# A change to a kernel

A Trainium2 kernel in raw Bass. Each change is traced through the code before it is run; then its result is given, and at the end why.

## The inputs

From the reference program:

~~~python
kernel_name = 'mk_decoder_preln_d2_seqx_r8_11ed19'
~~~

The reference program's inputs, by name, type and shape:

~~~text
x: float32 [8, 256, 128]
ctx_1024: float32 [8, 256, 128]
L0_attn_Wp: float32 [128, 384]
L0_attn_bp: float32 [384]
L0_attn_Wu: float32 [128, 128]
L0_attn_bu: float32 [128]
L0_attn_Wo: float32 [128, 128]
L0_attn_bo: float32 [128]
L0_xattn_igate_kernel: float32 [384, 4]
L0_xattn_igate_bias: float32 [4]
L0_xattn_fgate_kernel: float32 [384, 4]
L0_xattn_fgate_bias: float32 [4]
L0_xattn_rms_scale: float32 [32]
L0_ffn_waff: float32 [8, 128]
L0_ffn_W1: float32 [8, 128, 512]
L0_ffn_b1: float32 [8, 512]
L0_ffn_W2: float32 [8, 512, 128]
L0_ffn_b2: float32 [8, 128]
L0_ffn_affinity_threshold: float32 []
L1_attn_Wg: float32 [128, 128]
L1_attn_bg: float32 [128]
L1_attn_Wv: float32 [128, 128]
L1_attn_bv: float32 [128]
L1_attn_Wd: float32 [128, 128]
L1_attn_bd: float32 [128]
L1_xattn_wq: float32 [128, 128]
L1_xattn_wk: float32 [128, 128]
L1_xattn_wv: float32 [128, 128]
L1_xattn_wo: float32 [128, 128]
L1_ffn_w12: float32 [8, 512, 128]
L1_ffn_w3: float32 [8, 128, 256]
L1_ffn_gate_w: float32 [8, 128]
~~~

## The kernel

This version passes the check below. Parts that the changes do not touch are left out, as marked.

~~~python
from contextlib import ExitStack
import numpy as np
import concourse.bass as bass
from concourse import mybir
F32 = mybir.dt.float32
BF16 = mybir.dt.bfloat16
I32 = mybir.dt.int32
ALU = mybir.AluOpType
ACT = mybir.ActivationFunctionType
AX = mybir.AxisListType
B, S, D = 8, 256, 128
P = 128
T = B * S // P
C = 4
CT = T // C
CW = CT * P
BC = CW // S
NH = 4
HD = D // NH
R = B * NH
E = 8
# ... lines 22 to 25 left out
NP = B * NA
CUT = 2 * P + P
QG = P // AD
OW = 32
HW = 64
OG = P // OW
SETS = -(-NP // 3)
SLOTS = NP // OG
RING = 3
AHEAD = 4
NEG = -1.0e30
LN_EPS = 1e-5
COLS = {}
C_SLOTS = T + E - 1
C_GROUPS = -(-C_SLOTS // CT)
C_ZERO = C_SLOTS * P
TOP = 2
PARTS = (range(0, T - 2 * CT), range(T - 2 * CT, T - CT), range(T - CT, T))
SLOT_DELAY = 2
F_SLOTS = [TOP * len(part) + E - 1 for part in PARTS]
F_GROUPS = [-(-n // CT) for n in F_SLOTS]
FIRST_SLOT = [sum(F_SLOTS[:p]) for p in range(len(PARTS) + 1)]
FIRST_GROUP = [sum(F_GROUPS[:p]) for p in range(len(PARTS) + 1)]
MAX_SLOTS = max([C_SLOTS] + F_SLOTS)
def _pack_columns():
# ... lines 51 to 57 stand in the diff
NCOLS = _pack_columns()
CONST = {"ident": (0, P), "neg_ji": (P, P), "neg_ij": (2 * P, P), "before": (3 * P, 2 * S), "after": (3 * P + 2 * S, 2 * S),
         "earlier": (3 * P + 4 * S, P), "tile_sizes": (4 * P + 4 * S, T),
         "slot": (4 * P + 4 * S + T, MAX_SLOTS), "spare": (4 * P + 4 * S + T + MAX_SLOTS, T)}
NCONST = CONST["spare"][0] + T
def build(nc, x, ctx_in, ctxT_in, small_in, const_in, wp_in, wu_in, wo_in, w1_in, w2_in, lw_in, aw_in, sel_in, w12_in, w3_in, out):
    es = ExitStack()
    with es:
        def sb(name, shape, dt=F32):
            return es.enter_context(nc.sbuf_tensor(name, shape, dt))
        def sem(name):
            return es.enter_context(nc.semaphore(name))
        X = sb("X", [P, T, D])
        XN = sb("XN", [P, T, D])
        XNT = [sb(f"XNT{i}", [P, T * P]) for i in range(2)]
        small = sb("small", [P, NCOLS])
        const = sb("const", [P, NCONST])
        ctxT = sb("ctxT", [P, T * P])
        ones = sb("ones", [P, P])
        ident_b = sb("ident_b", [P, P], BF16)
        neg_ji_b = sb("neg_ji_b", [P, P], BF16)
        neg_ij_b = sb("neg_ij_b", [P, P], BF16)
        wp = sb("wp", [P, 3 * D])
# ... lines 81 to 97 left out
        zpad = sb("zpad", [P, 2, 68 * B])
        gkv = sb("gkv", [P, 8])
        sel_room = sb("sel_room", [P, R * P])
        sel = sel_room[0:3 * R, 0:R * P // 2].bitcast(BF16).rearrange("p (r m) -> p r m", m=P)
        gp = sb("gp", [3 * R, S], BF16)
        g_part = sb("g_part", [R, S], BF16)
        g_i = sb("g_i", [R, S])
        g_f = sb("g_f", [R, S])
        g_n = sb("g_n", [R, S])
        g_l = sb("g_l", [R, S])
        g_e = sb("g_e", [R, S])
        g_cs = sb("g_cs", [R, S])
        g_b = sb("g_b", [R, S])
        g_g = sb("g_g", [R, S])
        g_m = sb("g_m", [R, S])
        bT = sb("bT", [P, 2, 2, R])
        v_room = sb("v_room", [P, 2 * NP * (AD + 1) + OW])
        vaug = v_room[:, 0:T * NH * (HD + 1)].rearrange("p (t h d) -> p t h d", t=T, h=NH)
        score_room = sb("score_room", [P, RING * 3 * CUT])
        cT = score_room[:, 0:2 * NH * CUT].rearrange("p (n c) -> p n c", n=2 * NH)
        hn = sb("hn", [P, 2 * NH])
        hr = sb("hr", [P, 2 * NH])
        hh = sb("hh", [P, 2 * NH, HD])
        hq = sb("hq", [P, 2 * NH, HD])
        hv = sb("hv", [P, 2 * NH])
        hv2 = sb("hv2", [P, 2 * NH])
        rms1 = sb("rms1", [P, HD])
# ... lines 125 to 129 left out
        dec = h_room[:, 0:3 * CUT].rearrange("p (n c) -> p n c", n=3)
        OB = h_room[:, 3 * CUT:3 * CUT + 2 * S]
# ... lines 132 to 179 left out
        yg = XNT[1][:].rearrange("p (n c) -> p n c", n=C)
        v_tm = h_room[:, 4 * CW:8 * CW].rearrange("p (b i d) -> p b i d", i=2, d=D)
        first_max_of = sb("first_max_of", [P, RING * OG * OW])
        pT = score_room[:].rearrange("p (v r c) -> p v r c", v=RING, r=3)
        orec = sb("orec", [P, 2, OG])
        Os = sb("Os", [P, 2, 2 * NA, AD])
        Otm = sb("Otm", [P, 2, 2, D])
        OT = sb("OT", [P, 2, 2 * P])
        w12 = scan_room[:, 0:4, :].rearrange("p a (n c) -> p (a n) c", n=2)
        w3 = ctxT[:].rearrange("p (e k d) -> p e k d", e=E, k=GH)
        f_p2 = sb("f_p2", [P, T])
        f_xg = [XNT[1][:].rearrange("p (t d) -> p t d", d=P), h_room[:, T * P:].rearrange("p (t d) -> p t d", d=P),
                w_room[:, 0:2 * T * P].rearrange("p (t d) -> p t d", d=P)]
        f_hS = h_room[:, 8 * P:8 * P + 4 * GH * P].rearrange("p (n k c) -> p n k c", n=2, k=2 * GH)
        f_xgT = sel_room[:, 0:2 * CW].rearrange("p (n c) -> p n c", n=2)
        w12_now = sel_room[:, 2 * CW:4 * CW].rearrange("p (n f) -> p n f", n=2)
        f_yg = sel_room[:, 4 * CW:8 * CW].rearrange("p (n c) -> p n c", n=4)
        f_back_rows = w_room[:, E * FK * P:].rearrange("p (j t d) -> p j t d", j=TOP, d=P)
        f_m2 = sb("f_m2", [P, T])
        f_z = sb("f_z", [P, T])
        f_e = sb("f_e", [P, T])
        f_p = sb("f_p", [P, T])
# ... lines 202 to 207 stand in the diff
        psum = es.enter_context(nc.psum_tensor("bank", [P, 8 * 512], F32))
        ps = [psum[:, i * 512:(i + 1) * 512] for i in range(8)]
        def banks(first, n):
            return psum[:, first * 512:(first + n) * 512].rearrange("p (r c) -> p r c", c=512)
        v_d = nc.dram_tensor("v_rows", (B, 2, P, D), F32, kind="Internal").ap()
        o_d = nc.dram_tensor("o_rows", (T, P, D), F32, kind="Internal").ap()
        xg_d = nc.dram_tensor("slot_rows", ((C_SLOTS + T) * P, D), F32, kind="Internal").ap()
        y_d = nc.dram_tensor("slot_outputs", ((C_SLOTS + 1) * P, D), F32, kind="Internal").ap()
        f_xg_d = [nc.dram_tensor(f"part_rows{h}", (F_SLOTS[h] * P, D), F32, kind="Internal").ap() for h in range(len(PARTS))]
        f_y_d = [nc.dram_tensor(f"part_outputs{h}", (F_SLOTS[h] * P, D), F32, kind="Internal").ap() for h in range(len(PARTS))]
        def problems(rows):
            return rows.rearrange("i p (g d) -> (i p g) d", d=AD).rearrange("(n p) d -> p n d", p=P)
        def col(name):
            a, w = COLS[name]
            return small[:, a:a + w]
        def cst(name):
            a, w = CONST[name]
            return const[:, a:a + w]
        ident = cst("ident")
        s_x = [sem(f"s_x{k}") for k in range(2)]
        s_small = sem("s_small")
        s_ident = sem("s_ident")
        s_const = sem("s_const")
        s_wa = sem("s_wa")
        s_ctxT = sem("s_ctxT")
# ... lines 233 to 240 left out
        pool_seq = sem("pool_seq")
        act_seq = sem("act_seq")
        var_ready = sem("var_ready")
        rstd_ready = sem("rstd_ready")
        pow_asked = sem("pow_asked")
        pow_done = sem("pow_done")
        xn_ready = sem("xn_ready")
        xnt_turned = sem("xnt_turned")
        xnt_ready = sem("xnt_ready")
        a_proj = sem("a_proj")
        a_gate = sem("a_gate")
        a_drive = sem("a_drive")
        a_pow = sem("a_pow")
        a_shrink = sem("a_shrink")
        a_decay = sem("a_decay")
        a_scan = sem("a_scan")
        a_out = sem("a_out")
        a_add = sem("a_add")
        a_bias = sem("a_bias")
        pool_const = sem("pool_const")
        b_gates = sem("b_gates")
        b_pad = sem("b_pad")
        b_exp = sem("b_exp")
# ... lines 264 to 269 stand in the diff
        b_pv = sem("b_pv")
        b_ov = sem("b_ov")
        b_ot = sem("b_ot")
        b_num = sem("b_num")
        c_sq = sem("c_sq")
        c_gb = sem("c_gb")
        c_num = sem("c_num")
        c_wn = sem("c_wn")
        c_wsum = sem("c_wsum")
        c_wsq = sem("c_wsq")
        c_sum = sem("c_sum")
        c_mean = sem("c_mean")
        c_z = sem("c_z")
        c_sig = sem("c_sig")
        c_oh = sem("c_oh")
        c_turn = sem("c_turn")
        c_turned = sem("c_turned")
        c_row = sem("c_row")
        c_cnt = sem("c_cnt")
        c_nd = sem("c_nd")
        c_g0 = sem("c_g0")
        c_g0c = sem("c_g0c")
        c_base = sem("c_base")
# ... lines 293 to 361 left out
        DECAY_BANK, SCORE_BANK = (2, 3, 0), (4, 5, 1)
# ... lines 363 to 377 left out
        def batch_at(step, offset):
            for b in range(B):
# ... lines 380 to 440 left out
        def _(sp):
            def load_x(k, tiles):
                sp.dma_start(X[:, tiles, :], x.rearrange("(t p) d -> p t d", p=P)[:, tiles, :]).then_inc(s_x[k], 16)
            load_x(0, slice(0, CT))
# ... lines 445 to 447 left out
            load_x(1, slice(CT, T))
            sp.dma_start(wo[:], wo_in).then_inc(s_wa, 16)
            sp.dma_start(const[:, P:], const_in[:, P:]).then_inc(s_const, 16)
            sp.dma_start(ctxT[:], ctxT_in).then_inc(s_ctxT, 16)
            sp.dma_start(aw[:], aw_in).then_inc(s_aw, 16)
            sp.dma_start(sel_room[0:3 * R, 0:R * P // 2], sel_in).then_inc(s_sel, 16)
            for h in range(NH):
                sp.dma_start(vaug[:, :, h, 0:HD],
                             ctx_in.rearrange("(t p) (h d) -> p t h d", p=P, h=NH)[:, :, h, :]).then_inc(s_ctx, 16)
# ... lines 457 to 466 left out
            for b in range(B):
# ... lines 468 to 473 left out
            sp.wait_ge(e_kvd, 16 * B)
            for b in range(B):
# ... lines 476 to 495 left out
            for b in range(B):
                if b == B - 1:
# ... lines 498 to 512 left out
            rows = out.rearrange("(t p) d -> p t d", p=P)
            for c in range(C):
                sp.wait_ge(f_acc, c + 1)
                sp.dma_start(rows[:, c * CT:(c + 1) * CT, :], X[:, c * CT:(c + 1) * CT, :]).then_inc(s_out, 16)
            sp.wait_ge(s_out, 16 * C)
        @block.gpsimd
        def _(pool):
            pool.memset(ones[:], 1.0)
            pool.memset(power[:, 0:1], -0.5)
            pool.memset(power[:, 1:2], 0.5).then_inc(pool_seq, 1)
# ... lines 523 to 526 left out
            pool.memset(v_room[:, T * NH * (HD + 1):T * NH * (HD + 1) + HW], 0.0)
            pool.memset(vaug[:, :, :, HD:HD + 1], 1.0).then_inc(pool_const, 1)
# ... lines 529 to 534 left out
            pool.wait_ge(pool_seq, 1)
            pool.wait_ge(s_small, 16)
            pow_count = [0]
            def scale_and_offset(c):
                ln_count[0] += 1
                pow_count[0] += 1
                pool.wait_ge(var_ready, ln_count[0])
                t0, t1 = c * CT, (c + 1) * CT
                pool.tensor_tensor(rstd[:, t0:t1], vareps[:, t0:t1], power[:, 0:1].to_broadcast([P, CT]), ALU.pow).then_inc(a_pow, 1)
                pool.wait_ge(a_pow, pow_count[0])
                pool.tensor_tensor(offset[:, t0:t1], neg_mean[:, t0:t1], rstd[:, t0:t1], ALU.mult).then_inc(rstd_ready, 1)
            for c in range(C):
                scale_and_offset(c)
            for c in range(C):
                pool.wait_ge(xn_ready, c + 1)
                if c < 2:
                    pool.wait_ge(s_x[c], 16)
                ch = X[:, c * CT:(c + 1) * CT, :]
                pool.tensor_tensor(ch, ch, col("bo").unsqueeze(1).to_broadcast([P, CT, D]), ALU.add).then_inc(a_bias, 1)
            pool.tensor_tensor(gkv[:], col("gk"), col("gv"), ALU.add).then_inc(pool_seq, 1)
            pool.wait_ge(pool_seq, 2)
            for n, g in enumerate((col("gq"), gkv[:])):
                z = zpad[:, n, :].rearrange("p (b s) -> p b s", s=68)
                for k in range(2):
                    last = pool.tensor_copy(z[:, :, 32 * k:32 * k + 4],
                                            g[:, 4 * k:4 * k + 4].unsqueeze(1).to_broadcast([P, B, 4]))
# ... lines 561 to 569 stand in the diff
                pool.tensor_tensor(hv[:], hv2[:], power[:, 0:1].to_broadcast([P, 2 * NH]), ALU.pow).then_inc(pow_done, 1)
            for c in range(EARLY, C):
                rstd_of(c)
            pool.wait_ge(c_sq, T)
            pool.tensor_tensor(xnm[:], xsq[:], power[:, 1:2].to_broadcast([P, T]), ALU.pow).then_inc(pow_done, 1)
            pool.wait_ge(c_zero, 32)
            pool.wait_ge(c_rows, 1)
            for t in range(T):
                pool.indirect_dma_start(out=xg_d, out_offset=bass.IndirectOffsetOnAxis(ap=to_row[:, t:t + 1], axis=0),
                                        in_=XN[:, t, :], in_offset=None).then_inc(c_sent, 16)
            pool.memset(v_room[:, 2 * NP * (AD + 1):], 0.0)
            pool.memset(Va[:, :, AD:AD + 1], 1.0).then_inc(e_fill, 1)
            for g in range(C_GROUPS):
                pool.wait_ge(slot_stored[g], 16)
            def fetch_tokens(c, which):
                for t in which:
                    t += c * CT
                    pool.indirect_dma_start(out=XN[:, t, :], out_offset=None, in_=y_d,
                                            in_offset=bass.IndirectOffsetOnAxis(ap=from_row[:, t:t + 1], axis=0)).then_inc(token_back[c], 16)
            fetch_tokens(0, range(CT))
            for c in range(C):
                if c + 1 < C:
                    fetch_tokens(c + 1, range(CT - 1))
# ... lines 593 to 600 left out
            for step in range(LAST):
# ... lines 602 to 611 left out
                for i in range(T):
                    h = part_at(step, AT_SEND + i)
                    if h is not None and i < len(PARTS[h]):
# ... lines 615 to 618 left out
                        for j in range(TOP):
                            pool.indirect_dma_start(out=f_xg_d[h], out_offset=bass.IndirectOffsetOnAxis(ap=f_rows[:, j, t:t + 1], axis=0),
                                                    in_=XN[:, t, :], in_offset=None).then_inc(f_sent[h], 16)
# ... lines 622 to 629 left out
        def _(act):
            act.dma_start(small[:], small_in).then_inc(s_small, 16)
            ln_count = [0]
            def copy_xnt(layer):
                def one(c):
                    n = ln_count[0]
                    act.wait_ge(xnt_turned, n + 1)
# ... lines 637 to 639 left out
            def apply_norm(c):
                ln_applied[0] += 1
                act.wait_ge(rstd_ready, ln_applied[0])
                for t in range(c * CT, (c + 1) * CT):
                    last = act.activation(XN[:, t, :], X[:, t, :], ACT.Identity, bias=offset[:, t:t + 1], scale=rstd[:, t:t + 1])
                last.then_inc(xn_ready, 1)
            def copy_front(layer, c):
                act.wait_ge(xnt_turned, layer * C + c + 1)
                act.activation(XNT[layer][:, c * CW:(c + 1) * CW], A_TURN[:], ACT.Copy).then_inc(xnt_ready, 1)
            def a_sigmoid(c):
# ... lines 650 to 652 left out
                act.activation(gate[:, c % 2, :], ps[A_BANK[c % 2][0]][:], ACT.Sigmoid, bias=col("bw")).then_inc(a_gate, 1)
            def a_tanh(c):
                act.wait_ge(a_proj, 3 * c + 2)
                act.activation(tnh[:, c % 2, :], ps[A_BANK[c % 2][1]][:], ACT.Tanh, bias=col("bk")).then_inc(a_gate, 1)
# ... lines 657 to 660 left out
            act.wait_ge(pool_seq, 1)
# ... lines 662 to 692 left out
            for b in range(B // 2):
# ... lines 694 to 696 left out
            for b in range(B // 2, B):
                copy_keys_values(b)
            act.wait_ge(b_turn, 1)
            act.activation(bT[:], ps[2][:, 0:4 * R], ACT.Copy).then_inc(b_turned, 1)
# ... lines 701 to 707 left out
            def next_layer(c):
                cp(c)
                for t in range(c * CT, (c + 1) * CT):
                    act.activation(sqj[:], XN[:, t, :], ACT.Square, accum_out=xsq[:, t:t + 1]).then_inc(c_sq, 1)
                    act.wait_ge(c_sq, t + 1)
            for r in range(R):
                b, h = divmod(r, NH)
                act.wait_ge(b_sc, r + 1)
                if r >= 3:
                    act.wait_ge(b_ct, r - 2)
                if r % NH == 2 and r > NH:
                    copy_values(r // NH - 1)
                act.activation(dec[:, r % 3, 0:S], ps[DECAY_BANK[r % 3]][:, 0:S], ACT.Exp, bias=bT[:, 0, 0, r:r + 1])
                act.activation(dec[:, r % 3, S:CUT], ps[DECAY_BANK[r % 3]][:, S:CUT], ACT.Exp,
                               bias=bT[:, 0, 1, r:r + 1]).then_inc(b_dec, 1)
            copy_values(B - 1)
# ... lines 724 to 755 left out
            def spread(bank, c, q):
                return (bank[:].rearrange("p (g m t) -> p m t g", g=4, t=NA),
                        slice(BC * NA // OG * c, BC * NA // OG * (c + 1)), slice(4 * q, 4 * q + 4))
            def copy_keys(k):
# ... lines 760 to 762 left out
                slots = slice(BC * NA // OG * c, BC * NA // OG * (c + 1))
                act.activation(KT[:, slots, :].rearrange("p m (t g) -> p m t g", g=QG)[:, :, :, parts], src,
                               ACT.Identity, bias=col("one_row")).then_inc(e_ktc, 1)
            for k in range(KEYS_FIRST):
                copy_keys(k)
            def d_apply(c):
                act.wait_ge(rstd_ready, D_AT[3, c] + 1)
                act.wait_ge(c_acc, c + 1)
                for t in range(c * CT, (c + 1) * CT):
                    last = act.activation(XN[:, t, :], X[:, t, :], ACT.Identity, bias=offset[:, t:t + 1], scale=rstd[:, t:t + 1])
                last.then_inc(d_xn, 1)
            def d_copy(layer, c):
                act.wait_ge(xnt_turned, D_AT[layer, c] + 1)
                act.activation(XNT[layer % 2][:, c * CW:(c + 1) * CW], ps[(layer - 3) * 3][:], ACT.Copy).then_inc(xnt_ready, 1)
            def d_gates(c):
                if c >= 2:
                    act.wait_ge(d_scan, c - 1)
                for k, (dst, func, bias) in enumerate(((gate, ACT.Sigmoid, "bg"), (tnh, ACT.Tanh, "bv"), (state, ACT.Sigmoid, "bd"))):
                    act.wait_ge(d_proj, 3 * c + k + 1)
                    act.activation(dst[:, c % 2, :], ps[2 + k][:], func, bias=col(bias)).then_inc(d_act, 1)
# ... lines 783 to 800 left out
            for step in range(LAST):
                v = set_at(step, AT_J)
                if v is not None:
# ... lines 804 to 807 left out
                    act.activation(pT[:, v % RING, 0:n, :], banks(3, n)[:, :, 0:CUT], ACT.Exp, scale=-float(AD) ** -0.5).then_inc(e_p, 1)
# ... lines 809 to 841 left out
                if h is not None:
                    part = slice(PARTS[h].start, PARTS[h].stop)
# ... lines 844 to 854 left out
        def _(pe):
            ln_count = [0]
            def turn_xn(c):
# ... lines 858 to 861 left out
                for i in range(CT):
                    last = pe.transpose(ps[n % 2][:, i * P:(i + 1) * P], XN[:, c * CT + i, :], ident)
                last.then_inc(xnt_turned, 1)
                ln_count[0] += 1
            pe.wait_ge(s_ident, 16)
            def turn_front(layer, c):
# ... lines 868 to 871 left out
                for i in range(CT):
                    last = pe.transpose(A_TURN[:, i * P:(i + 1) * P], XN[:, c * CT + i, :], ident)
                last.then_inc(xnt_turned, 1)
# ... lines 875 to 893 left out
            def ctx_gates(c):
                if c == 0:
                    pe.wait_ge(b_pad, 1)
                    pe.wait_ge(s_ctxT, 16)
                    pe.wait_ge(a_gate, 2 * C - 3)
                for b in range(BC * c, BC * (c + 1)):
                    pe.matmul(ps[G_BANK][0:2 * R, 0:S], zpad[:, 1, b * 64:b * 64 + 64], ctxT[:, b * S:(b + 1) * S], start=(b == 0), stop=False)
            def x_gates(c):
                pe.wait_ge(xnt_ready, C + c + 1)
                for b in range(BC * c, BC * (c + 1)):
                    last = pe.matmul(ps[G_BANK][0:2 * R, 0:S], zpad[:, 0, b * 64:b * 64 + 64], XNT[1][:, b * S:(b + 1) * S],
                                     start=False, stop=(b == B - 1))
                last.then_inc(b_gates, 1)
            def keys_values(b):
# ... lines 908 to 913 left out
                for i in range(2):
                    t = 2 * b + i
                    last = pe.matmul(ps[KV_BANK[b % 4]][:, i * D:(i + 1) * D], ctxT[:, t * P:(t + 1) * P], awv, start=True, stop=True)
# ... lines 917 to 933 left out
                ctx_gates(c)
            x_gates(1)
            pe.wait_ge(c_wsq, 1)
            pe.wait_ge(a_drive, C)
            pe.matmul(ps[7][:, 0:E], ones[:], wsq[:], start=True, stop=True).then_inc(c_wn, 1)
            keys_values(0)
            keys_values(1)
            turn_front(1, 2)
            keys_values(2)
            x_gates(2)
            keys_values(3)
            turn_front(1, 3)
            x_gates(3)
            for b in range(B // 2, B):
                keys_values(b)
            ln_count[0] = 2 * C
            xt = XNT[1]
            pe.wait_ge(b_dve, 2)
            pe.wait_ge(b_exp, 2)
            for n, src in enumerate((g_b, g_e)):
                for i in range(2):
                    at = (2 * n + i) * R
                    last = pe.transpose(ps[2][:, at:at + R], src[:, i * P:(i + 1) * P], ident[0:R, 0:R])
# ... lines 957 to 964 stand in the diff
                    pe.wait_ge(e_kvc, B)
                    pe.wait_ge(s_sel, 16)
                    pe.wait_ge(b_dve, 3)
                if r >= 3:
                    pe.wait_ge(b_dec, r - 2)
                    pe.wait_ge(b_ct, r - 2)
                dk, sk = ps[DECAY_BANK[r % 3]], ps[SCORE_BANK[r % 3]]
                pe.matmul(dk[:, 0:S], sel[:, r, :], gp[:], start=True, stop=False)
# ... lines 973 to 980 stand in the diff
                    pe.wait_ge(s_ctx, 16 * NH)
                    pe.wait_ge(pool_const, 1)
                else:
                    pe.wait_ge(b_ov, b)
                for q in range(2):
                    for i in range(2):
                        for f in range(2):
                            h = 2 * q + f
                            at = ((2 * b + i) * NH + h) * (HD + 1)
                            last = pe.matmul(ps[6][HW * f:HW * (f + 1), q * S + i * P:(q + 1) * S], v_room[:, at:at + HW],
                                             cT[:, (NH * b + h) % (2 * NH), i * S:CUT if i else S], start=(i == 0), stop=(i == 1))
                last.then_inc(b_pv, 1)
            def b_turn_values(b):
                pe.wait_ge(b_ov, b + 1)
                if b >= 1:
                    pe.wait_ge(b_num, 2 * b - 1)
                for n in range(4):
                    last = pe.transpose(ps[7][:, n * P:(n + 1) * P], OB[:, n * P:(n + 1) * P], ident)
                last.then_inc(b_ot, 1)
            for r in range(R):
                b_scores(r)
                if r % NH == 1 and r > NH:
                    b_values(r // NH - 1)
                if r % NH == 3 and r > NH:
                    b_turn_values(r // NH - 1)
            b_values(B - 1)
            b_turn_values(B - 1)
            xt = XNT[0]
            for c in range(C):
                if c == 0:
                    pe.wait_ge(b_dec, R)
                    pe.wait_ge(b_ct, R)
                turn_xn(c)
                pe.wait_ge(xnt_ready, 2 * C + c + 1)
                for t in range(c * CT, (c + 1) * CT):
                    last = pe.matmul(ps[2][:, t * E:(t + 1) * E], xt[:, t * P:(t + 1) * P], col("waffT"), start=True, stop=True)
# ... lines 1017 to 1052 left out
            for c in range(C):
# ... lines 1054 to 1056 left out
                for i in range(CT):
# ... lines 1058 to 1060 left out
                    last = pe.matmul(o, ones[0:E, :], col("b2")[0:E, :], start=False, stop=True)
# ... lines 1062 to 1098 left out
            def d_turn_norm(layer, c):
# ... lines 1100 to 1108 left out
                for i in range(CT):
                    last = pe.transpose(ps[(layer - 3) * 3][:, i * P:(i + 1) * P], XN[:, c * CT + i, :], ident)
                last.then_inc(xnt_turned, 1)
# ... lines 1112 to 1131 left out
            def keys(k):
# ... lines 1133 to 1135 left out
                by_head(awk, ctxT, c, q, ps[6 + k % 2]).then_inc(e_kt, 1)
            for k in range(KEYS_FIRST):
                keys(k)
# ... lines 1139 to 1150 left out
            def place_of(n):
                m, j = divmod(n, OG)
                return m, slice(OW * j, OW * (j + 1)), QT[m // 16][:, m % 16, :]
            def first_pass(u):
# ... lines 1155 to 1161 left out
                for n in problems_of(u):
                    m, rows, q = place_of(n)
                    pe.matmul(ps[n % 3][:, P:CUT], q[rows, P:S], KT[rows, m, :], start=False, stop=True, skip_group_check=True)
                for n in problems_of(u):
                    m, rows, q = place_of(n)
                    last = pe.matmul(ps[n % 3][:, 0:P], q[rows, 0:P], KT[rows, m, 0:P], start=False, stop=True, skip_group_check=True)
                last.then_inc(e_i, 1)
            pe.wait_ge(s_lw, 16)
            for c in range(C):
# ... lines 1171 to 1173 left out
                if c < C - 1:
                    for i in range(2):
                        keys(KEYS_FIRST + 2 * c + i)
# ... lines 1177 to 1187 left out
            pe.wait_ge(e_va, 16 * B)
# ... lines 1189 to 1194 left out
            for step in range(LAST):
# ... lines 1196 to 1202 left out
                if v is not None:
# ... lines 1204 to 1206 left out
                    for n in problems_of(v):
                        m, rows, q = place_of(n)
                        pe.matmul(ps[3 + n % 3][:, 0:S], KT[rows, m, 0:P], QM[rows, m % AHEAD, :], start=True, stop=True)
                    for n in problems_of(v):
                        m, rows, q = place_of(n)
                        last = pe.matmul(ps[3 + n % 3][:, S:CUT], KT[rows, m, P:S], QM[rows, m % AHEAD, P:S], start=True, stop=True)
                    last.then_inc(e_j, 1)
                m = slot_at(step, AT_PV)
                if m is not None:
                    f = next_fill("pv", m)
                    pe.wait_ge(e_causal, last_set(m) + 1)
                    for i in range(2):
                        for j in range(OG):
# ... lines 1220 to 1222 left out
                            last = pe.matmul(o, w, pT[:, n // 3 % RING, n % 3, i * S:CUT if i else S], start=(i == 0), stop=(i == 1))
# ... lines 1224 to 1246 left out
                if c is not None:
                    f = next_fill("norm", c)
                    pe.wait_ge(xn_ready, 4 * C + 2 + c + 1)
                    for i in range(CT):
                        last = pe.transpose(fill_bank(f)[:, i * P:(i + 1) * P], XN[:, c * CT + i, :], ident)
                    last.then_inc(e_turn, 1)
                c = chunk_at(step, AT_GATE)
                if c is not None:
                    f = next_fill("gate", c)
                    wait_read(pe, fill_of["norm", c])
                    for i in range(CT):
                        t = c * CT + i
                        last = pe.matmul(fill_bank(f)[:, i * E:(i + 1) * E], XNT[0][:, t * P:(t + 1) * P], col("gateT"), start=True, stop=True)
# ... lines 1260 to 1269 left out
                if turn is not None:
# ... lines 1271 to 1273 left out
                    rows = slot_rows_of(h, g)
                    t0, t1 = group_tiles(h, g)
                    for i in range(t1 - t0):
                        last = pe.transpose(fill_bank(f)[:, i * P:(i + 1) * P], rows[:, i, :], ident)
# ... lines 1278 to 1311 left out
        def _(dve):
# ... lines 1313 to 1328 left out
            def tile_apply(c, i):
# ... lines 1330 to 1333 left out
                last = dve.tensor_scalar(XN[:, t, :], X[:, t, :], mv[:, t, 0:1], rstd[:, t:t + 1], ALU.subtract, ALU.mult)
# ... lines 1335 to 1346 left out
            def a_inputs(c):
# ... lines 1348 to 1351 left out
                dve.scalar_tensor_tensor(out=drive[:, k, :], in0=ps[A_BANK[k][2]][:], scalar=col("bu"), in1=gate[:, k, :],
                                         op0=ALU.add, op1=ALU.mult).then_inc(a_drive, 1)
                dve.wait_ge(a_gate, 2 * c + 2)
                dve.scalar_tensor_tensor(out=decay[:, k, :], in0=tnh[:, k, :], scalar=-1.0, in1=gate[:, k, :],
                                         op0=ALU.add, op1=ALU.mult).then_inc(a_shrink, 1)
            def a_scan_chunk(c):
# ... lines 1358 to 1362 left out
                for b in range(BC):
                    sl = slice(b * S, (b + 1) * S)
                    last = dve.tensor_tensor_scan(state[:, k, sl], decay[:, k, sl], drive[:, k, sl], 0.0, ALU.mult, ALU.add)
                last.then_inc(a_scan, 1)
            def front_stats(c):
# ... lines 1368 to 1372 left out
                dve.tensor_scalar(neg_mean[:, t0:t1], mv[:, t0:t1, 0], -1.0, None, ALU.mult)
# ... lines 1374 to 1392 left out
            dve.tensor_tensor(wsq[:], col("waffT"), col("waffT"), ALU.mult).then_inc(c_wsq, 1)
            a_residual(C - 1)
            front_stats(C - 1)
            dve.tensor_scalar(rms1[:], col("rms"), 1.0, None, ALU.add)
# ... lines 1397 to 1403 left out
            gb = col("gbias")
            link(dve.tensor_scalar(g_f[:], ps[G_BANK][R:2 * R, 0:S], gb[R:2 * R, :], None, ALU.add))
            dve.scalar_tensor_tensor(out=g_n[:], in0=g_f[:], scalar=-1.0, in1=g_f[:], op0=ALU.mult, op1=ALU.min).then_inc(b_dve, 1)
            dve.tensor_scalar(g_l[:], g_f[:], 0.0, None, ALU.min)
            link(dve.tensor_scalar(g_i[:], ps[G_BANK][0:R, 0:S], gb[0:R, :], None, ALU.add))
# ... lines 1409 to 1412 left out
            link(dve.tensor_tensor_scan(g_cs[:], ones[0:R, 0:1].to_broadcast([R, S]), g_l[:], 0.0, ALU.mult, ALU.add))
# ... lines 1414 to 1416 left out
            link(dve.tensor_copy(gp[0:R, :], g_g[:]))
            link(dve.tensor_tensor(g_l[:], g_g[:], gp[0:R, :], ALU.subtract))
            link(dve.tensor_copy(g_part[:], g_l[:]))
            dve.tensor_copy(gp[R:2 * R, :], g_part[:])
            link(dve.tensor_tensor(g_f[:], g_l[:], g_part[:], ALU.subtract))
            dve.tensor_copy(gp[2 * R:3 * R, :], g_f[:]).then_inc(b_dve, 1)
            dve.wait_ge(c_wn, 1)
            dve.tensor_copy(wsum[:], ps[7][:, 0:E]).then_inc(c_wsum, 1)
            def b_divide(b):
                o = ps[7][:].rearrange("p (n d) -> p n d", d=HW)
                dve.wait_ge(b_ot, b + 1)
                em = bT[:, 1, :, NH * b:NH * b + NH].rearrange("p i (q f) -> p q i f", q=2)
                link(dve.tensor_tensor(hn[:].rearrange("p (q i f) -> p q i f", q=2, i=2),
                                       o[:, :, HD].rearrange("p (q i f) -> p q i f", q=2, i=2), em, ALU.max))
                link(dve.tensor_scalar(hn[:], hn[:], 1e-6, None, ALU.add))
                link(dve.reciprocal(hr[:], hn[:]))
                dve.tensor_tensor(hh[:], o[:, :, 0:HD], hr[:].unsqueeze(2).to_broadcast([P, 2 * NH, HD]), ALU.mult).then_inc(b_num, 1)
                dve.wait_ge(b_num, 2 * b + 1)
                link(dve.tensor_tensor(hq[:], hh[:], hh[:], ALU.mult))
                link(dve.tensor_reduce(hv[:], hq[:], AX.X, ALU.add))
                dve.tensor_scalar(hv2[:], hv[:], 1.0 / HD, 1e-6, ALU.mult, ALU.add).then_inc(pow_asked, 1)
            def b_norm(b):
                dve.wait_ge(pow_done, b + 1)
                link(dve.tensor_tensor(hq[:], hh[:], hv[:].unsqueeze(2).to_broadcast([P, 2 * NH, HD]), ALU.mult))
                link(dve.tensor_tensor(hh[:], hq[:], rms1[:].unsqueeze(1).to_broadcast([P, 2 * NH, HD]), ALU.mult))
                xx = X[:, 2 * b:2 * b + 2, :].rearrange("p i (q w) -> p q i w", q=2)
                dve.tensor_tensor(xx, xx, hh[:].rearrange("p (q i f) d -> p q i (f d)", q=2, i=2), ALU.add).then_inc(b_num, 1)
            for r in range(R):
                b, h = divmod(r, NH)
                dve.wait_ge(b_dec, r + 1)
                if r >= 2 * NH:
                    dve.wait_ge(b_pv, b - 1)
                dve.scalar_tensor_tensor(out=cT[:, r % (2 * NH), :], in0=ps[SCORE_BANK[r % 3]][:, 0:CUT], scalar=float(HD) ** -0.5,
                                         in1=dec[:, r % 3, :], op0=ALU.mult, op1=ALU.mult).then_inc(b_ct, 1)
                if h == 1 and b >= 2:
                    b_norm(b - 2)
                for c in range(EARLY):
                    k = r - (NH * (BC * c + 3) + 1)
                    if k == 0:
                        dve.wait_ge(b_num, 2 * BC * (c + 1))
                    if k in (0, 1):
                        tile_stats(c * CT + 2 * k, c * CT + 2 * k + 2)
                    if k == 2:
                        chunk_variance(c)
                    if 4 <= k < 4 + CT:
                        if c == 0 and k == 4:
                            dve.wait_ge(e_kvd, 16 * B)
                        tile_apply(c, k - 4)
                if h == 3 and b >= 1:
                    b_divide(b - 1)
            b_norm(B - 2)
# ... lines 1468 to 1473 stand in the diff
            dve.wait_ge(pow_done, B + 1)
            link(dve.tensor_tensor(den[:], xnm[:].unsqueeze(2).to_broadcast([P, T, E]),
                                   wn[:].unsqueeze(1).to_broadcast([P, T, E]), ALU.mult))
            link(dve.tensor_scalar(den[:], den[:], 1e-9, None, ALU.add))
            link(dve.reciprocal(rden[:], den[:]))
            dve.wait_ge(c_num, 1)
            link(dve.tensor_tensor(aff[:], ps[2][:, 0:T * E].rearrange("p (t e) -> p t e", e=E), rden[:], ALU.mult))
            dve.tensor_reduce(asum[:], aff[:], AX.XY, ALU.add).then_inc(c_sum, 1)
            link(dve.tensor_reduce(amax[:], aff[:], AX.X, ALU.max))
            def first_max(dst, scores, best, tiles=slice(0, T)):
                n = tiles.stop - tiles.start
                link(dve.tensor_tensor(eq[:, tiles], scores[:, tiles], best[:, tiles].unsqueeze(2).to_broadcast([P, n, E]), ALU.is_equal))
                link(dve.tensor_tensor(pri[:, tiles], eq[:, tiles], col("prio").unsqueeze(1).to_broadcast([P, n, E]), ALU.mult))
                link(dve.tensor_reduce(pm[:, tiles], pri[:, tiles], AX.X, ALU.max))
                return dve.tensor_tensor(dst[:, tiles], pri[:, tiles], pm[:, tiles].unsqueeze(2).to_broadcast([P, n, E]), ALU.is_equal)
            def slot_places(n, in_tile, in_all):
                total, running, over, place = (sums[:, k * E * T:k * E * T + E * n] for k in range(4))
                total, running, over = (a.rearrange("p (e t) -> p e t", e=E) for a in (total, running, over))
                place = place.rearrange("p (t e) -> p t e", e=E)
                link(dve.tensor_copy(total, in_all.rearrange("p (t e) -> p e t", e=E)))
                link(dve.tensor_tensor_scan(running.rearrange("p e t -> p (e t)"), ones[:, 0:E * n], total.rearrange("p e t -> p (e t)"),
                                            0.0, ALU.mult, ALU.add))
                link(dve.tensor_tensor(running, running, total, ALU.subtract))
# ... lines 1497 to 1500 left out
                link(dve.tensor_tensor_scan(tile_end[:], ones[:, 0:E], tiles_of[:], 0.0, ALU.mult, ALU.add))
                link(dve.tensor_tensor(shift[:], tile_end[:], tiles_of[:], ALU.subtract))
                link(dve.scalar_tensor_tensor(out=shift[:], in0=shift[:], scalar=float(P), in1=running[:, :, 0], op0=ALU.mult, op1=ALU.subtract))
# ... lines 1504 to 1513 left out
            dve.scalar_tensor_tensor(out=zc[:], in0=ps[7][:, 0:1], scalar=1.0 / (T * P * E), in1=col("thr"),
                                     op0=ALU.mult, op1=ALU.subtract).then_inc(c_z, 1)
# ... lines 1516 to 1518 left out
            link(dve.tensor_scalar(cap[:], sg[:], float(S), 4.0, ALU.mult, ALU.max))
            link(dve.tensor_scalar(cap[:], cap[:], float(S), None, ALU.min))
            for t in range(T):
                dve.wait_ge(c_row, t + 1)
                m = (t % 2) * S
                row = ps[4 + t % 2][:, 0:S]
                lo, hi = (slice(0, P), slice(0, S)) if t % 2 == 0 else (slice(0, S), slice(P, S))
# ... lines 1526 to 1528 left out
                dve.scalar_tensor_tensor(out=cj[:, 0, lo], in0=row[:, lo], scalar=own, in1=cst("before")[:, m:m + S][:, lo],
                                         op0=ALU.is_ge, op1=ALU.mult, accum_out=cnt[:, 0, t:t + 1])
                dve.scalar_tensor_tensor(out=cj[:, 1, hi], in0=row[:, hi], scalar=own, in1=cst("after")[:, m:m + S][:, hi],
                                         op0=ALU.is_gt, op1=ALU.mult, accum_out=cnt[:, 1, t:t + 1]).then_inc(c_cnt, 1)
# ... lines 1533 to 1535 left out
            link(dve.tensor_tensor(disp[:], oh[:], keep[:].unsqueeze(2).to_broadcast([P, T, E]), ALU.mult))
            dve.tensor_scalar(ndisp[:], disp[:], -1.0, 1.0, ALU.mult, ALU.add).then_inc(c_nd, 1)
# ... lines 1538 to 1540 left out
            link(dve.tensor_tensor(place, place, disp[:], ALU.mult))
            dve.tensor_scalar(unsent[:], keep[:], -1.0, 1.0, ALU.mult, ALU.add)
            link(dve.tensor_reduce(row_of[:], place, AX.X, ALU.add))
            link(dve.tensor_tensor(unsent[:], unsent[:], cst("spare"), ALU.mult))
# ... lines 1545 to 1550 left out
            def c_weights(n):
# ... lines 1552 to 1557 left out
                b1 = col("b1").rearrange("p (e k) -> p e k", e=E)
# ... lines 1559 to 1576 left out
            def c_residual(c):
# ... lines 1578 to 1581 left out
                dve.tensor_tensor(ch, XN[:, c * CT:(c + 1) * CT, :], ch, ALU.add).then_inc(c_acc, 1)
            def d_scan_chunk(c):
# ... lines 1584 to 1587 left out
                dve.tensor_scalar(decay[:, k, :], state[:, k, :], 0.998, 0.001, ALU.mult, ALU.add)
                link(dve.tensor_tensor(gate[:, k, :], gate[:, k, :], tnh[:, k, :], ALU.mult))
                for b in range(BC):
                    sl = slice(b * S, (b + 1) * S)
                    last = dve.tensor_tensor_scan(drive[:, k, sl], decay[:, k, sl], gate[:, k, sl], 0.0, ALU.mult, ALU.add)
# ... lines 1593 to 1627 left out
            def best_two(h):
                part = slice(PARTS[h].start, PARTS[h].stop)
                link(dve.tensor_reduce(amax[:, part], aff[:, part], AX.X, ALU.max))
                link(first_max(oh, aff, amax, part))
                link(dve.scalar_tensor_tensor(out=rden[:, part], in0=oh[:, part], scalar=-3.0e38, in1=aff[:, part], op0=ALU.mult, op1=ALU.add))
# ... lines 1633 to 1636 left out
            def route(h):
                part = slice(PARTS[h].start, PARTS[h].stop)
# ... lines 1639 to 1644 left out
                for j, pick in enumerate((oh, ndisp)):
                    link(dve.tensor_tensor(eq[:, part], place, pick[:, part], ALU.mult))
# ... lines 1647 to 1655 left out
                link(dve.tensor_tensor(f_p2[:, part], f_e[:, part], f_m2[:, part], ALU.mult))
# ... lines 1657 to 1671 left out
            for step in range(LAST):
# ... lines 1673 to 1681 left out
                if m is not None:
# ... lines 1683 to 1686 left out
                    for i in range(2):
                        half = slice(i * P, (i + 1) * P)
                        last = dve.scalar_tensor_tensor(out=QM[:, m % AHEAD, half], in0=fill_bank(f)[:, 0:P], scalar=col("half")[:, i:i + 1],
                                                        in1=QT[m // 16][:, m % 16, half], op0=ALU.mult, op1=ALU.subtract)
                    last.then_inc(e_read, 1)
                if u is not None:
                    dve.tensor_reduce(best[:, :, AD + 1], banks(0, n)[:, :, P:CUT], AX.X, ALU.max).then_inc(e_max, 1)
                g = slot_at(step, AT_GROUP)
                if g is not None:
# ... lines 1696 to 1704 left out
                    dve.tensor_tensor(dst, o[:, :, :, 0:AD], orec[:].unsqueeze(3).to_broadcast([P, 2, OG, AD]), ALU.mult).then_inc(e_read, 1)
# ... lines 1706 to 1738 left out
                if slot is not None:
# ... lines 1740 to 1744 left out
                    dve.tensor_tensor(f_hS[:, n % 2, GH:, :], ps[n % 2][:, GH * P:].rearrange("p (k c) -> p k c", k=GH),
                                      f_hS[:, n % 2, 0:GH, :], ALU.mult).then_inc(f_mul, 1)
# ... lines 1747 to 1758 left out
            for c in range(C):
                dve.wait_ge(token_back[c], 16 * CT + 16 * TOP * CT)
                for j, weight in enumerate((f_m2, f_p2)):
                    for t in range(c * CT, (c + 1) * CT):
                        last = dve.scalar_tensor_tensor(out=X[:, t, :], in0=f_back_rows[:, j, t, :], scalar=weight[:, t:t + 1],
                                                        in1=X[:, t, :], op0=ALU.mult, op1=ALU.add)
                    last.then_inc((f_first, f_acc)[j], 1)
                    dve.wait_ge((f_first, f_acc)[j], c + 1)
def _constants():
    c = np.zeros((P, NCONST), np.float32)
    i = np.arange(P)
    c[:, 0:P] = np.eye(P, dtype=np.float32)
    c[:, P:2 * P] = np.where(i[:, None] > i[None, :], NEG, 0.0)
    c[:, 2 * P:3 * P] = np.where(i[None, :] > i[:, None], NEG, 0.0)
    for name, values in (("earlier", i[:, None] < i[None, :]), ("tile_sizes", P * np.arange(T)[None, :]),
                         ("slot", np.arange(MAX_SLOTS)[None, :]), ("spare", C_ZERO + P * np.arange(T)[None, :] + i[:, None])):
        at, width = CONST[name]
        c[:, at:at + width] = values
    s = np.arange(S)
    for h in range(2):
        before = (s[None, :] < (h * P + i)[:, None]).astype(np.float32)
# ... lines 1780 to 1782 left out
def kernel(**inputs):
# ... lines 1784 to 1786 left out
    g = {k: np.asarray(v) for k, v in inputs.items()}
    small = np.zeros((P, NCOLS), np.float32)
    def put(name, a):
        at, w = COLS[name]
        small[0:a.shape[0], at:at + w] = a
    def by_head(w):
        padded = np.zeros((D, QG, OW), np.float32)
        padded[:, :, 0:AD] = w.reshape(D, QG, AD)
        return padded.reshape(D, QG * OW)
    bp = g["L0_attn_bp"].reshape(3, D)
    put("bw", bp[0][:, None])
    put("bk", bp[1][:, None])
    put("bu", g["L0_attn_bu"][:, None])
    put("bg", g["L1_attn_bg"][:, None])
    put("bv", g["L1_attn_bv"][:, None])
    put("bd", g["L1_attn_bd"][:, None])
    put("b1", g["L0_ffn_b1"].reshape(E * FK, P).T)
    gi, gf = g["L0_xattn_igate_kernel"].reshape(3, D, NH), g["L0_xattn_fgate_kernel"].reshape(3, D, NH)
    for n, name in enumerate(("gq", "gk", "gv")):
        put(name, np.concatenate([gi[n], gf[n]], axis=1))
    put("gbias", np.concatenate([np.tile(g["L0_xattn_igate_bias"], B), np.tile(g["L0_xattn_fgate_bias"], B)])[:, None])
    put("thr", np.broadcast_to(g["L0_ffn_affinity_threshold"].reshape(1, 1), (P, 1)))
    put("rms", np.broadcast_to(g["L0_xattn_rms_scale"][None, :], (P, HD)))
    put("bo", np.broadcast_to(g["L0_attn_bo"][None, :], (P, D)))
    put("waffT", g["L0_ffn_waff"].T)
# ... lines 1812 to 1817 stand in the diff
    selector = np.where(rows == np.arange(R)[None, :, None], 0xBF80BF80, 0).astype(np.uint32)
    selector = np.ascontiguousarray(np.broadcast_to(selector, (3 * R, R, P // 2))).reshape(3 * R, R * P // 2)
    arrays = {
        "x": g["x"].reshape(B * S, D),
        "ctx": g["ctx_1024"].reshape(B * S, D),
        "ctxT": g["ctx_1024"].reshape(B * S, D).T,
        "small": small,
        "const": _constants(),
        "wp": g["L0_attn_Wp"],
        "wu": g["L0_attn_Wu"],
        "wo": g["L0_attn_Wo"],
        "w1": g["L0_ffn_W1"].transpose(1, 0, 2),
        "w2": g["L0_ffn_W2"].reshape(E, FK, P, D).transpose(2, 0, 1, 3),
        "lw": np.concatenate([g["L1_attn_Wg"].T, g["L1_attn_Wv"].T, g["L1_attn_Wd"].T], axis=1),
        "aw": np.concatenate([by_head(g["L1_xattn_wq"].T), by_head(g["L1_xattn_wk"].T), g["L1_xattn_wv"].T, g["L1_xattn_wo"].T], axis=1),
        "sel": selector.view(np.float32),
        "w12": g["L1_ffn_w12"].transpose(2, 0, 1),
        "w3": g["L1_ffn_w3"].reshape(E, D, GH, P).transpose(3, 0, 2, 1),
    }
    nc = _bacc.Bacc("TRN2", target_bir_lowering=False, num_devices=1)
    feed, args = {}, []
    for name, a in arrays.items():
        a = np.ascontiguousarray(a)
        feed[f"in_{name}"] = a
        args.append(nc.dram_tensor(f"in_{name}", a.shape, _mybir.dt.from_np(a.dtype), kind="ExternalInput").ap())
    args.append(nc.dram_tensor("out_x", (B * S, D), F32, kind="ExternalOutput").ap())
    build(nc, *args)
    r = _run(nc, [feed], core_ids=[0])
    return r.results[0]["out_x"].reshape(B, S, D)
~~~

## The check

Each version is built for the chip and then run in the instruction-level simulator with its race detector on. The run must end, and the outputs must be finite and agree with the reference within bounds. A version can fail by a data race, a semaphore race, a deadlock, NaN or inf, wrong values, a read of memory that it has not written, or a refusal by the build. The simulator fills memory that was never written with NaN and refuses most reads of bytes that still belong to an earlier tile.

## Change 1, to the kernel above

~~~diff
--- before.py
+++ after.py
@@ -51,7 +51,7 @@
     at = 0
     for name, width in (("bw", 1), ("bk", 1), ("bu", 1), ("bg", 1), ("bv", 1), ("bd", 1), ("b1", E * FK),
                         ("gq", 8), ("gk", 8), ("gv", 8), ("gbias", 1), ("thr", 1), ("rms", HD), ("bo", D),
-                        ("waffT", E), ("gateT", E), ("b2", D), ("prio", E), ("one_row", 1), ("half", 2)):
+                        ("waffT", E), ("gateT", E), ("b2", D), ("prio", E), ("one_row", 1), ("half", 2), ("head", NH)):
         COLS[name] = (at, width)
         at += width
     return at
@@ -202,6 +202,7 @@
         KT = w_room[:].rearrange("p (m s) -> p m s", s=S)
         QT = [room.rearrange("p (m s) -> p m s", s=S) for room in (h_room[:], sel_room[:])]
         QM = sb("QM", [P, AHEAD, S])
+        head_keys = [QM[:], XN[:, 2 * CT:, :].rearrange("p (h i) d -> p h (i d)", i=2)]
         Va = v_room[:, 0:2 * NP * (AD + 1)].rearrange("p (n d) -> p n d", d=AD + 1)
         OV = sb("OV", [P, 2, S])
         zero_row = OV[:, 0, 0:P]
@@ -264,6 +265,7 @@
         b_dve = sem("b_dve")
         b_turn = sem("b_turn")
         b_turned = sem("b_turned")
+        b_keys = sem("b_keys")
         b_sc = sem("b_sc")
         b_dec = sem("b_dec")
         b_ct = sem("b_ct")
@@ -561,9 +563,21 @@
             last.then_inc(b_pad, 1)
             for c in range(C):
                 scale_and_offset(c)
+            def spread_keys(b):
+                if b >= 2:
+                    pool.wait_ge(b_sc, NH * (b - 1))
+                for h in range(NH):
+                    last = pool.tensor_scalar(head_keys[b % 2][:, h, :], ctxT[:, b * S:(b + 1) * S], col("head")[:, h:h + 1], None, ALU.mult)
+                last.then_inc(b_keys, 1)
+            pool.wait_ge(s_ctxT, 16)
+            spread_keys(0)
+            pool.wait_ge(xnt_turned, 2 * C)
+            spread_keys(1)
             pool.wait_ge(c_wsum, 1)
             pool.tensor_tensor(wn[:], wsum[:], power[:, 1:2].to_broadcast([P, E]), ALU.pow)
             for b in range(B):
+                if b >= 1 and b + 1 < B:
+                    spread_keys(b + 1)
                 if chunk_behind(b + 1) is not None:
                     rstd_of(chunk_behind(b + 1))
                 pool.wait_ge(pow_asked, b + 1)
@@ -957,8 +971,10 @@
             last.then_inc(b_turn, 1)
             def b_scores(r):
                 b, h = divmod(r, NH)
-                row = slice(HD * h, HD * h + HD)
+                keys = head_keys[b % 2][:, h, :]
                 i0 = b * S
+                if h == 0:
+                    pe.wait_ge(b_keys, b + 1)
                 if r == 0:
                     pe.wait_ge(b_turned, 1)
                     pe.wait_ge(c_wsum, 1)
@@ -973,8 +989,8 @@
                 pe.matmul(dk[:, 0:P], ident_b[:], neg_ji_b[:], start=False, stop=True)
                 pe.matmul(dk[:, S:CUT], sel[:, r, :], gp[:, P:S], start=True, stop=False)
                 pe.matmul(dk[:, S:CUT], ident_b[:], neg_ji_b[:], start=False, stop=True)
-                pe.matmul(sk[:, 0:S], ctxT[row, i0:i0 + P], xt[row, i0:i0 + S], start=True, stop=True)
-                pe.matmul(sk[:, S:CUT], ctxT[row, i0 + P:i0 + S], xt[row, i0 + P:i0 + S], start=True, stop=True).then_inc(b_sc, 1)
+                pe.matmul(sk[:, 0:S], keys[:, 0:P], xt[:, i0:i0 + S], start=True, stop=True)
+                pe.matmul(sk[:, S:CUT], keys[:, P:S], xt[:, i0 + P:i0 + S], start=True, stop=True).then_inc(b_sc, 1)
             def b_values(b):
                 pe.wait_ge(b_ct, NH * (b + 1))
                 if b == 0:
@@ -1468,6 +1484,7 @@
             b_divide(B - 1)
             b_norm(B - 1)
             dve.wait_ge(e_kvd, 16 * B)
+            dve.wait_ge(b_sc, R)
             for c in range(EARLY, C):
                 dve.wait_ge(b_num, 2 * BC * (c + 1))
                 layer_norm(c)
@@ -1812,6 +1829,7 @@
     put("gateT", g["L1_ffn_gate_w"].T)
     put("b2", g["L0_ffn_b2"])
     put("one_row", (np.arange(P) % OW // 2 == AD // 2).astype(np.float32)[:, None])
+    put("head", (np.arange(P)[:, None] // HD == np.arange(NH)[None, :]).astype(np.float32))
     put("half", (np.arange(P)[:, None] % OW == AD + np.arange(2)[None, :]).astype(np.float32))
     put("prio", np.broadcast_to(np.arange(E, 0, -1, dtype=np.float32)[None, :], (P, E)))
     rows = np.arange(3 * R)[:, None, None] % R
~~~

### Trace

1. The diff, hunk by hunk.
   - `_pack_columns`: adds `("head", NH)`, four columns at the end of `small`; `NCOLS` grows by 4 (16 bytes per partition).
   - `head_keys`: two views, `QM[:]` ([P, 4, 256]) and `XN[:, 2 * CT:, :]` rearranged to [P, 4, 256].
   - New semaphore `b_keys`.
   - Pool: `spread_keys(b)` writes `head_keys[b % 2]` from `ctxT` and `head`; calls for b = 0, 1 before the `c_wsum` wait, then b + 1 inside the batch loop.
   - PE `b_scores`: stationary operand becomes `keys`, the moving one becomes all 128 rows of `xt`; a wait on `b_keys` at h == 0.
   - DVE: `dve.wait_ge(b_sc, R)` before the layer norm of chunks from EARLY on.
   - Host: `put("head", ...)`.

2. Shapes. T = 16, CT = 4, CW = 512, BC = 2, R = 32, HD = 32. `XN[:, 8:, :]` holds 8 tiles of 128; `(h i) d -> h (i d)` with i=2 gives h = 4 and 256 columns. QM is [P, AHEAD=4, S=256]. Both match NH = 4 heads by 256 keys. `small` is loaded by one DMA from an array of width `NCOLS`, so the host and chip sizes agree; `put("head", ...)` writes 128 by 4. Columns of other names keep their offsets. Growth is 16 bytes per partition, plus one semaphore; neither total can be formed from the printed lines.

3. Arithmetic. `head[p, h]` is 1 where p // 32 == h. `keys[p, s] = ctxT[p, s] * head[p, h]`, so contracting over 128 rows against `xt[:, ...]` leaves rows 32h to 32h+31, the old `row` slice. Zero rows multiply finite `ctxT` by 0. `xt = XNT[1]` full width is read; all 128 partitions of it were written by `copy_front`, since `x_gates` already reads `XNT[1][:, ...]`. Outputs remain 256 and 128 columns in one bank. Operands are F32 SBUF. Legal.

4. Pool operand legality. `tensor_scalar` on gpsimd, SBUF to SBUF, pointer scalar `col("head")[:, h:h + 1]` of [P, 1] fp32. The pool waited `s_small` 16 earlier; `s_ctxT` is newly waited at 16, and `ctxT` is one DMA. Is `ctxT` later overwritten? `w3` is a view of `ctxT`, but it belongs to the last layer; the PE reads `ctxT` for `KT` keys before that. That closes.

5. QM as buffer 0. Its other writer is the DVE in the step loop, `QM[:, m % AHEAD, half]`, read by PE's j pass, after layer four's chain. Batches 0, 2, 4, 6 use it. DVE waits `b_sc` R before going on to later code, which covers PE reads; the pool writes precede those reads through `b_keys`. No early reader of QM is printed. Closed.

6. XN tiles 8..15 as buffer 1, first write by `spread_keys(1)`. Who reads those tiles before? ACT's `apply_norm` writes `XN` for layer 0 and the second norm; PE `turn_front` reads them into `A_TURN`, with `xnt_turned` incremented once per chunk: layer 0 gives 4, layer 1 gives 8. `wait_ge(xnt_turned, 2 * C)` = 8 is the last `turn_front(1, 3)`; transposes complete in order on PE per the Trainium skill on the tensor engine. So the reads and, through `xn_ready`, the writes are behind. The wait is a `ge` on PE increments only. Later increments come from `turn_xn` and `d_turn_norm`, on the same engine. Closed.

7. Deadlock at that wait? The pool must have done everything `turn_front(1, 3)` needs: `scale_and_offset` for all four chunks of the second norm precedes `spread_keys`, and `a_bias` precedes it too. `b_pad` is incremented before. PE's `keys_values(0)` and others wait on lines that are left out, presumably the ACT copies; `wsq` goes through DVE and does not need `wn`. The pool at `xnt_turned` 8 holds back `wn`, whose user is the DVE after the batches. Closed on printed lines.

8. Batch loop order. Prologue: spread 0, 1. Pool at b = 0: no spread, then `pow_asked` 1. At b = 1: `spread_keys(2)` waits `b_sc` >= 4*(1) = 4, meaning batch 0 scores complete, then overwrites QM. At b = 6: `spread_keys(7)` waits `b_sc` 24, batch 5 done, correct since 7 uses XN last read by batch 5. Each gives one `b_keys`: total 8, and PE waits up to 8. Exact.

9. Does the circular demand resolve? PE batch 2 needs `b_keys` 3, issued by the pool at b = 1 after `pow_done` 1, which needs `pow_asked` 1 from DVE `b_divide(0)`, run at r = 7 (b = 1, h = 3) after `b_ct` 8. It needs `b_ot` 1: PE `b_turn_values(0)` is issued at r = 7 after `b_scores(7)`. DVE at r = 7 needs `b_dec` 8, PE's scores of batch 1: available. So PE stalls at r = 8 until the pool's `pow_done` 1 and the spread; the pool needs `b_ov` 1, from a copy by ACT: is ACT blocked? ACT's `copy_values(r // NH - 1)` is at `r % NH == 2 and r > NH`, so batch 0 at r = 6, before the decay of r = 6; fine. PE's `b_values(0)` is at r = 5. DVE reaches `b_divide(0)` without r = 8. General b: pool at b does spread b+1 after `pow_asked` b, i.e. `b_divide(b-1)` at DVE r = 4b+3; PE batch b+1 starts at r = 4b+4. Consistent.

10. `rstd_of(chunk_behind(b + 1))` in the pool loop sits after the spread. It waits for DVE chunk variance, at k == 2, from r = NH*(BC*c+3)+1+2: for c = 0, r = 15 at batch 3. Which b does `chunk_behind` name? That line is left out. DVE's `b_divide` of batch 2 is also at r = 15, asking pow 3 there, which pool takes at b = 2. If `chunk_behind(b + 1)` gave chunk 0 at b = 2, the pool waits `var_ready` from r = 15, having already issued spread 3 (needed for r = 12 to 15). At b = 3 spread 4 comes first and feeds r = 16. `tile_apply(0, 0)` at k = 4, r = 17, waits for rstd: with chunk 0 handled at b = 2 or b = 3 (after spread 4) the pool needs nothing past r = 16. Either resolves.

11. XN in the overlap: EARLY chunks write XN in `tile_apply(c, ...)` during batches, `XN[:, t, :]` with t = c*CT + i. If EARLY were 3 or more, tile 8 would collide with buffer 1. k for c = 2 would begin at r = 4*(4+3)+1 = 29 and end past R-1 = 31 before the k up to 7 apply; c = 1 begins at r = 21, k = 7 at 28. So EARLY is 2 by the loop's range, and tiles 0..7 only are touched. Chunks 2, 3 come in `layer_norm(c)` after `b_sc` 32. Closed by that added wait. The pool's writes of XN precede through `b_keys`.

12. ACT `next_layer` reads XN for the squares after the DVE's apply; unaffected. Does any other use of XN tiles 8..15 during batches exist? `e_kvd` waits guard XN against `e_kv` work: "if c == 0 and k == 4: dve.wait_ge(e_kvd, 16 * B)" and again "dve.wait_ge(e_kvd, 16 * B)" before the later chunks. `e_kvd` is a DMA count, sp waits it also. `tile_apply` writes XN tiles 0.. and needs the `v_d` stores done: what do those stores read? `copy_keys_values(b)` on ACT copies KV banks into some buffer; the DVE must wait for its stores before writing XN. That implies the staged values sit in XN. With 8 batches of 2*D = 256 columns, 2048 columns would be all of XN, tiles 2b, 2b+1. `keys_values(0)` starts before `turn_front(1, 2)`, so only tiles already turned can be staged: batches 0 to 3 in tiles 0..7, and batches 4 to 7 after `turn_front(1, 3)` in tiles 8..15. The view `v_tm` of `h_room` holds another value set, [P, b, 2, 128], and is the natural target instead, with 4 * CW to 8 * CW.

13. Test of that reading: `v_tm` lies in `h_room` after `dec` and `OB`; columns 2048 to 4095 for 8 batches of 256. If the values go there, the `e_kvd` wait before `tile_apply` has no XN purpose. `f_xg` shares `h_room` later, but that is the last layer. `layer_norm` writes only `stats`, `mv`, `vareps`, XN. So the wait on `e_kvd` is best explained by the stores' reading XN. Then buffer 1 is written by `spread_keys(1)` with waits on `s_ctxT` and `xnt_turned` only, neither of which covers ACT's copy of batches 4 to 7 nor its stores. PE waits `e_kvc` 8 before scores, but the pool does not. The store source and `copy_keys_values` body are left out, so this remains an inference, though the printed `e_kvd` guard has two occurrences, both just ahead of an XN write.

14. Consequence if so: the pool's write of tiles 8..15 after `xnt_turned` 8 and ACT's copies of batches 4 to 7, which start after the same point, are unordered writes of the same bytes, with the DMA reading them. The race detector would name it first.

15. Forecast. The arithmetic, counts and loop order close. The riskiest access is `spread_keys(1)` writing `XN[:, 8:16]` behind `xnt_turned` alone, while `e_kvd`, the wait that DVE takes before its own XN writes, is absent from the pool. A data race is the likelier result, short of certain because the staging lines are not printed.

Verdict before the run: it fails with a data race (chance of passing: 38 in 100).

### Result

The version passed the check. It also gave the right result on a Trainium2 chip.

## Why change 1 passed

A near version failed with a data race:

~~~text
RaceCondition: Serialization hazard (Pool instruction with Q7 core 0 reading SBUF partitions 32-47 then Pool instruction with Q7 core 2 reading SBUF partitions 32-47): the earlier instruction is Pool instruction #47 and engine Pool is only synchronized with Pool instructions through #41 when the current instruction issues; two Q7 cores both reading, or both writing, the same 16 SBUF partitions at the same time can corrupt data and hang the Pool engine (seen on trn2 hardware). Make the Pool engine wait for the earlier instruction's completion before it issues the current one.
Earlier instruction:
[cut]
~~~

From that version to this one:

~~~diff
--- before.py
+++ after.py
@@ -52,5 +52,5 @@
     for name, width in (("bw", 1), ("bk", 1), ("bu", 1), ("bg", 1), ("bv", 1), ("bd", 1), ("b1", E * FK),
                         ("gq", 8), ("gk", 8), ("gv", 8), ("gbias", 1), ("thr", 1), ("rms", HD), ("bo", D),
-                        ("waffT", E), ("gateT", E), ("b2", D), ("prio", E), ("one_row", 1), ("half", 2)):
+                        ("waffT", E), ("gateT", E), ("b2", D), ("prio", E), ("one_row", 1), ("half", 2), ("head", NH)):
         COLS[name] = (at, width)
         at += width
@@ -568,13 +568,9 @@
                     pool.wait_ge(b_sc, NH * (b - 1))
                 for h in range(NH):
-                    rows = slice(HD * h, HD * (h + 1))
-                    last = pool.tensor_copy(head_keys[b % 2][rows, h, :], ctxT[rows, b * S:(b + 1) * S])
+                    last = pool.tensor_scalar(head_keys[b % 2][:, h, :], ctxT[:, b * S:(b + 1) * S], col("head")[:, h:h + 1], None, ALU.mult)
                 last.then_inc(b_keys, 1)
-            pool.memset(head_keys[0], 0.0).then_inc(pool_seq, 1)
-            pool.wait_ge(xnt_turned, 2 * C)
-            pool.memset(head_keys[1], 0.0).then_inc(pool_seq, 1)
-            pool.wait_ge(pool_seq, 4)
             pool.wait_ge(s_ctxT, 16)
             spread_keys(0)
+            pool.wait_ge(xnt_turned, 2 * C)
             spread_keys(1)
             pool.wait_ge(c_wsum, 1)
@@ -1834,4 +1830,5 @@
     put("b2", g["L0_ffn_b2"])
     put("one_row", (np.arange(P) % OW // 2 == AD // 2).astype(np.float32)[:, None])
+    put("head", (np.arange(P)[:, None] // HD == np.arange(NH)[None, :]).astype(np.float32))
     put("half", (np.arange(P)[:, None] % OW == AD + np.arange(2)[None, :]).astype(np.float32))
     put("prio", np.broadcast_to(np.arange(E, 0, -1, dtype=np.float32)[None, :], (P, E)))
~~~

The easiest place to break was the Pool engine's own queue.

The near version copied with `rows = slice(HD * h, HD * (h + 1))`. At h = 1 the read of `ctxT[rows, ...]` starts at partition 32, so core 0 reads 32-47. A following full-width instruction starting at 0 gives 32-47 to core 2: exactly the message's pair. The later one is likely the `wn` `tensor_tensor`, behind only `pool.wait_ge(c_wsum, 1)`, which does not count the copies. If ids run consecutively, #41 is the second memset and #47 the h = 1 copy of `spread_keys(1)`.

This version writes `head_keys[b % 2][:, h, :]` from `ctxT[:, ...]`. Every operand there starts at 0 and spans 128 partitions, so the same core keeps the same partitions. The multiply by `col("head")[:, h:h + 1]` supplies the zeros that the memsets had supplied, since `put("head", ...)` is 1 only where `np.arange(P)[:, None] // HD` equals the head.

Reuse of both buffers holds through `b_sc`, and the later XN writes through `dve.wait_ge(b_sc, R)`.

The trace in hindsight. Steps 12 to 14 went wrong. Step 12 says of the `e_kvd` guards, "That implies the staged values sit in XN", and step 13 calls this "best explained". A wait's position before an XN write was taken as proof of which buffer the stores read. The printed `v_tm` view, [P, 8, 2, 128] in `h_room`, fits the stored values exactly, and step 12 itself called it "the natural target"; step 13 dropped it. The clean run shows no unordered access to XN tiles 8 to 15. What the `e_kvd` guards protect is not printed.

Step 4 checked memory, dtype and pointer scalar of the new `tensor_scalar`, but no step asked at which partition each Pool operand starts. The full-range slice `[:, h, :]` and `ctxT[:, ...]` would have closed it. Step 11's "EARLY is 2" is only an upper bound: the loop's range rules out 3, not 1. The semaphore counts in steps 8 to 10 recount correctly.

To carry over. Do not infer a buffer from where a wait stands when a printed view already fits.
